# A change to a kernel

A Trainium2 kernel in raw Bass. Each change is traced through the code before it is run; then its result is given, and at the end why.

## The inputs

From the reference program:

~~~python
kernel_name = 'mk_audio_tower_d1_tok_audfeat256_r4_5b3251'
~~~

The reference program's inputs, by name, type and shape:

~~~text
x: float32 [16, 256, 64]
L0_tok_w: float32 [5, 1, 64]
L0_tok_b: float32 [64]
L0_tok_gamma: float32 [64]
L0_tok_beta: float32 [64]
L0_tok_alpha: float32 [64]
L0_attn_rotations: float32 [1, 64, 4, 4]
L0_attn_norm1_g: float32 [64]
L0_attn_norm1_b: float32 [64]
L0_attn_q_w: float32 [64, 64]
L0_attn_kv_w: float32 [64, 128]
L0_attn_norm2_g: float32 [64]
L0_attn_norm2_b: float32 [64]
L0_attn_fc1_w: float32 [64, 256]
L0_attn_fc1_b: float32 [256]
L0_attn_fc2_w: float32 [256, 64]
L0_attn_fc2_b: float32 [64]
L0_ffn_Wr: float32 [64, 8]
L0_ffn_W1s: float32 [64, 256]
L0_ffn_b1s: float32 [256]
L0_ffn_W2s: float32 [256, 64]
L0_ffn_b2s: float32 [64]
L0_ffn_W1p: float32 [8, 64, 256]
L0_ffn_b1p: float32 [8, 256]
L0_ffn_W2p: float32 [8, 256, 64]
L0_ffn_b2p: float32 [8, 64]
~~~

## The kernel

This version passes the check below. Parts that the changes do not touch are left out, as marked.

~~~python
from contextlib import ExitStack
import numpy as np
import concourse.bass as bass
from concourse import mybir
F32 = mybir.dt.float32
F16 = mybir.dt.float16
U32 = mybir.dt.uint32
ALU = mybir.AluOpType
ACT = mybir.ActivationFunctionType
AX = mybir.AxisListType.X
P = 128
C = 64
E = 8
FF = 256
NB, T2 = 16, 256
T = T2 // 2
GN_EPS = 1e-3
LN_EPS = 1e-5
TAPS = 5
HASHES, BUCKETS, HEADS = 4, 8, 8
M = HASHES * BUCKETS
GB = 4
GROUPS = NB // GB
TOK = GB * T
PAIRS = E // 2
CHUNKS = 2 + 2 * E
STEPS = CHUNKS // 2
MASKED = float(2.0 ** 100)
TINY = 1e-30
FULL = 8192.0
STAGE_SLOTS = 18
STAGE_AT = (0, 10, 20, 30)
MOE_RATE = 2
STEP_SLOT = [2 * k + 3 for k in range(STEPS - 1)] + [CHUNKS]
Z_SLOT = [STEP_SLOT[2 + 2 * j] for j in range(PAIRS)]
MBC_SLOT = {4: (0, 1), 5: (2, 3)}
LAST = CHUNKS + 1
MOE_STRIDE = CHUNKS
def schedule():
    order, tick, turn = [], 0, 0
    turns = [[(g, turn - MOE_STRIDE * g) for g in range(GROUPS) if 0 <= turn - MOE_STRIDE * g <= LAST]
             for turn in range(MOE_STRIDE * (GROUPS - 1) + LAST + 1)]
    while turn < len(turns):
        stages = [(g, tick - STAGE_AT[g]) for g in range(GROUPS) if 0 <= tick - STAGE_AT[g] < STAGE_SLOTS]
        order += [("head", g, slot) for g, slot in stages]
        for k in range(MOE_RATE if stages or tick < STAGE_AT[-1] else 1):
            if turn < len(turns) and all(tick >= STAGE_AT[g] + STAGE_SLOTS for g, _ in turns[turn]):
                order += [("moe", g, slot) for g, slot in turns[turn]]
                turn += 1
            if k == 0:
                order += [("stage", g, slot) for g, slot in stages]
        tick += 1
    return order
ORDER = schedule()
def expert(n):
    return (n - 2) // 4 * 2 + (n - 2) % 2
def part(n):
    return (n - 2) // 2 % 2
def columns(sections):
    at, starts = 0, {}
    for name, width in sections:
        starts[name] = at
        at += width
    return starts, at
STEM, N_STEM = columns([("conv_w", TAPS * C), ("conv_b", C), ("gamma", C), ("beta", C), ("alpha", C), ("fc2_b", C)])
EARLY, N_EARLY = columns([
# ... lines 67 to 70 left out
LATE, N_LATE = columns([("w1s", FF), ("w1p", E * FF), ("fc2", 2 * C), ("w2s", 2 * C), ("w2p", E * 2 * C)])
def constants():
# ... lines 73 to 77 left out
    kcol = np.zeros((P, 1), np.float32)
    kcol[C], kcol[C + 1] = MASKED, -MASKED
    return {
        "ident": np.eye(P),
        "fold": np.tile(np.eye(C), (2, 1)),
        "hmask": hmask,
        "vmask": np.concatenate([p // M + 4 * h == chan // 8 for h in range(2)], 1),
        "pri": np.tile(8.0 - np.arange(BUCKETS), (P, 1)),
        "iota": np.tile(np.arange(E), (P, 1)),
# ... lines 87 to 89 left out
def build(nc, xp, stem_d, early_d, late_d, out):
    (WQ, WROT, WFC1, WR, W1S, W1P), NW = (0, 64, 96, 352, 360, 616), 616 + E * FF
    SEGS = [(WQ, C), (WROT, 32), (WFC1, FF), (WR, E), (W1S, FF), (W1P, E * FF)]
    HEAD = 4
    ctx = ExitStack()
    with ctx:
        def sb(name, shape, dt=F32):
            return ctx.enter_context(nc.sbuf_tensor(name, shape, dt))
        def ring(name, shape, dt=F32):
            pair = [sb(f"{name}{k}", shape, dt) for k in range(2)]
            return lambda g: pair[g % 2]
        stem = sb("stem", [P, N_STEM])
        early = sb("early", [P, N_EARLY])
        late = sb("late", [P, N_LATE])
        ident16 = sb("ident16", [P, P], F16)
        sel16 = sb("sel16", [16, PAIRS, P], F16)
# ... lines 106 to 110 left out
        y_all = sb("y_all", [P, NB, C])
        wall = sb("wall", [P, WR])
# ... lines 113 to 122 left out
        gb1 = sb("gb1", [C, C + 1])
        kaug = sb("kaug", [C + 2, C + 1])
        vaug = sb("vaug", [C + 2, C])
# ... lines 126 to 129 left out
        yc = ring("yc", [P, GB, C])
        ysq = ring("ysq", [P, GB, C])
        sqs = ring("sqs", [P, GB])
        gve = ring("gve", [P, GB])
# ... lines 134 to 157 left out
        vbd = ring("vbd", [P, GB, 2, P])
# ... lines 159 to 168 left out
        h2 = ring("h2", [P, GB, C])
        xf = ring("xf", [P, GB, C])
        xs3 = ring("xs3", [P, GB, 2, C], F16)
        xT3 = ring("xT3", [P, TOK], F16)
# ... lines 173 to 186 left out
        def bank(name, shape):
            return ctx.enter_context(nc.psum_tensor(name, shape, F32))
        H = bank("H", [P, 2, 512])
        Y = bank("Y", [P, 2, 512])
        S = bank("S", [P, 2, 512])
        Tb = bank("Tb", [P, 512])
        Ub = bank("Ub", [P, 512])
        U16 = Ub[:, :].bitcast(F16)
        names = """
            x_in0 x_in1 x_in2 x_in3 stem_in early_in late_in static pool_step prep_step
            gained gb1 misc_ps misc consts16 amax_head amax_rest wmax_head wmax_rest scale_head scale_rest
            hi_head hi_rest lo_head lo_rest conv0 conv_rest
            stage_step ysum mean yc ysq sqs var gve grstd vv1 rr1 xhat xh1 xl1 xt1_ps xT1 q_ps qT rot_ps
# ... lines 200 to 204 left out
        s = {n: ctx.enter_context(nc.semaphore(n)) for n in names}
        class Chain:
            def __init__(self, eng, sem):
                self.eng, self.sem, self.n = eng, sem, 0
            def link(self, ins):
                self.n += 1
                ins.then_inc(self.sem, 1)
                self.eng.wait_ge(self.sem, self.n)
        def bc(ap, axis, shape):
            return ap.unsqueeze(axis).to_broadcast(shape)
        def sec(name, n, rows=P):
            return early[0:rows, EARLY[name]:EARLY[name] + n]
        def stem_row(name):
            return bc(stem[:, STEM[name]:STEM[name] + C], 1, [P, GB, C])
        def seg_src(k):
            at, n = SEGS[k]
            if k < 3:
                return wall[:, at:at + n]
            return sec("wr", n) if k == 3 else late[:, LATE["w1s" if k == 4 else "w1p"]:][:, 0:n]
        def late_w(name, *dims):
            return late[:, LATE[name]:LATE[name] + int(np.prod(dims)) * C]
# ... lines 226 to 228 left out
        CW = stem[:, STEM["conv_w"]:STEM["conv_w"] + TAPS * C]
        stored = [s[f"stored{g}"] for g in range(GROUPS)]
        x_in = [s[f"x_in{g}"] for g in range(GROUPS)]
        XROW = xp.shape[1] * C
        block = ctx.enter_context(nc.Block())
        @block.sync
        def _(sp):
            for g in range(GROUPS):
                src = bass.AP(xp.tensor, g * GB * XROW, [[2 * C, P], [XROW, GB], [1, TAPS * C]])
                sp.dma_start(x_taps[:, g, :, :], src).then_inc(x_in[g], 16)
                if g == 0:
                    sp.dma_start(late[:, :], late_d).then_inc(s["late_in"], 16)
            for g in range(GROUPS):
                sp.wait_ge(s["ot"], g + 1)
                sp.dma_start(out[GB * g:GB * g + GB].rearrange("b t c -> t b c"), ot(g)[:, :, :]).then_inc(stored[g], 16)
            for g in range(GROUPS):
                sp.wait_ge(stored[g], 16)
        @block.gpsimd
        def _(pool):
# ... lines 248 to 252 left out
            pool.sem_inc(s["static"], 1)
            def conv_piece(g, k):
                if k == 0:
                    pool.wait_ge(s["stem_in"], 16)
                    pool.wait_ge(x_in[g], 16)
                if k < 5:
                    tap = slice(C * k, C * k + C)
                    chain.link(pool.tensor_tensor(prod[:, :, tap], x_taps[:, g, :, tap], bc(CW[:, tap], 1, [P, GB, C]), ALU.mult))
                elif k < 7:
                    a, b, n = ((0, 128, 128), (0, 64, 64))[k - 5]
                    chain.link(pool.tensor_tensor(prod[:, :, a:a + n], prod[:, :, a:a + n], prod[:, :, b:b + n], ALU.add))
                elif k == 7:
                    chain.link(pool.tensor_tensor(prod[:, :, 0:64], prod[:, :, 0:64], prod[:, :, 256:320], ALU.add))
                else:
                    ins = pool.tensor_tensor(y_all[:, GB * g:GB * g + GB, :], prod[:, :, 0:64], stem_row("conv_b"), ALU.add)
                    ins.then_inc(s["conv_rest"], 1)
                    pool.wait_ge(s["conv_rest"], g)
            def rsqrt(ready, out_ap, in_ap, exponent, done, g):
                pool.wait_ge(s[ready], g + 1)
                pool.tensor_tensor(out_ap, in_ap, exponent, ALU.pow).then_inc(s[done], 1)
            def split_low(xs, full, high, done, g):
                pool.wait_ge(s[high], g + 1)
                pool.tensor_tensor(xs[:, :, 1, :], full, xs[:, :, 0, :], ALU.subtract).then_inc(s[done], 1)
            def moe(g, slot):
                for j in range(PAIRS):
                    if slot == Z_SLOT[j]:
                        if j == 0:
                            pool.wait_ge(s["zsum_init"], g + 1)
                        else:
                            pool.wait_ge(s["zadd"], PAIRS * g + j)
                        pool.wait_ge(s["z"], PAIRS * g + j + 1)
                        pool.tensor_tensor(zsum(g)[:, :], zsum(g)[:, :], zt[:, j % 2, :], ALU.add).then_inc(s["zadd"], 1)
            def stage(g, slot):
                if slot == 3:
# ... lines 287 to 289 left out
                elif slot == 5:
                    split_low(xs1(g), xhat(g)[:, :, 0:C], "xh1", "xl1", g)
                elif slot == 6:
                    chain.link(pool.tensor_tensor(rb(g)[:, :, :], h1(g)[:, :, :], stem_row("fc2_b"), ALU.add))
                elif slot == 12:
                    rsqrt("vv2", rr2(g)[:, :], vv2(g)[:, :], nhalf[:, 0:GB], "rr2", g)
                elif slot == 13:
                    split_low(xs2(g), yhat(g)[:, :, :], "yh", "yl", g)
                elif slot == 14:
                    pool.tensor_tensor(rb(g)[:, :, :], rb(g)[:, :, :], r(g)[:, :, :], ALU.add).then_inc(s["rb"], 1)
                elif slot == 15:
                    rsqrt("vv3", rr3(g)[:, :], vv3(g)[:, :], nhalf[:, 0:GB], "rr3", g)
                elif slot == 16:
                    split_low(xs3(g), xf(g)[:, :, :], "xh3", "xl3", g)
            def maxima(lo, hi, ready, done):
                pool.wait_ge(s[ready], 1)
                pool.partition_all_reduce(w_max[:, lo:hi], w_amax[:, lo:hi], P, bass.bass_isa.ReduceOp.max).then_inc(s[done], 1)
            maxima(0, HEAD, "amax_head", "wmax_head")
            pieces = [(g, k) for g in range(1, GROUPS) for k in range(9)]
            for part_, g, slot in ORDER:
                if part_ == "head":
                    continue
                (moe if part_ == "moe" else stage)(g, slot)
                if part_ == "stage" and pieces:
                    conv_piece(*pieces.pop(0))
                    if g == 0 and slot < 3:
                        conv_piece(*pieces.pop(0))
                        conv_piece(*pieces.pop(0))
                if (part_, g, slot) == ("stage", 0, 8):
                    maxima(HEAD, 6, "amax_rest", "wmax_rest")
        @block.scalar
        def _(act):
            act.dma_start(stem[:, :], stem_d).then_inc(s["stem_in"], 16)
            act.dma_start(early[:, :], early_d).then_inc(s["early_in"], 16)
            def high_parts(lo, hi, scaled, done):
                act.wait_ge(s[scaled], 1)
                for k in range(lo, hi):
                    at, n = SEGS[k]
                    ins = act.activation(w_hi[:, at:at + n], seg_src(k), ACT.Copy, scale=w_scale[:, k:k + 1])
                ins.then_inc(s[done], 1)
            def copy(ready, out_ap, in_ap, done, g):
                act.wait_ge(s[ready], g + 1)
                act.activation(out_ap, in_ap, ACT.Copy).then_inc(s[done], 1)
            def moe(g, slot):
                if slot < CHUNKS:
                    n = CHUNKS * g + slot
                    act.wait_ge(s["mm1"], n + 1)
                    if n >= 4:
                        act.wait_ge(s["mm2"], (n - 4) // 2 + 1)
# ... lines 339 to 357 left out
            def stage(g, slot):
# ... lines 359 to 366 left out
                elif slot == 10:
                    act.wait_ge(s["ssub"], g + 1)
                    act.activation(sexp(g)[:, :, :], sexp(g)[:, :, :], ACT.Exp).then_inc(s["sexp"], 1)
                elif slot == 11:
                    copy("et_ps", eT(g)[:, :, :].rearrange("p a b -> p (a b)"), S[:, :, :].rearrange("p a b -> p (a b)"),
                         "eT", g)
                elif slot == 13:
                    copy("yhat", xs2(g)[:, :, 0, :], yhat(g)[:, :, :], "yh", g)
                elif slot == 16:
                    copy("xf", xs3(g)[:, :, 0, :], xf(g)[:, :, :], "xh3", g)
            def head(g, slot):
                if slot == 6:
                    copy("xt1_ps", xT1(g)[:, :], U16[:, 0:TOK], "xT1", g)
                elif slot == 7:
                    act.wait_ge(s["q_ps"], g + 1)
                    act.activation(qT(g)[0:C, :], S[0:C, 0, :], ACT.Identity, bias=bq[:, 0:1],
                                   scale=inv_q[0:C, 0:1]).then_inc(s["qT"], 1)
                elif slot == 14:
                    copy("xt2_ps", xT2(g)[:, :], U16[:, 0:TOK], "xT2", g)
                elif slot == 15:
                    for c in range(2):
                        act.wait_ge(s["fc1_ps"], 2 * g + c + 1)
                        act.activation(fg(g)[:, c, :], S[:, c, :], ACT.Gelu, bias=bfc1[:, c:c + 1],
                                       scale=w_inv[:, 2:3]).then_inc(s["fg"], 1)
                elif slot == 17:
                    if g >= 2:
                        act.wait_ge(s["mm1"], CHUNKS * (g - 1))
                    copy("xt3_ps", xT3(g)[:, :], U16[:, 0:TOK], "xT3", g)
            for part_, g, slot in ORDER:
                {"head": head, "stage": stage, "moe": moe}[part_](g, slot)
                if (part_, g, slot) == ("stage", 0, 1):
                    high_parts(0, HEAD, "scale_head", "hi_head")
                if (part_, g, slot) == ("stage", 0, 8):
                    high_parts(HEAD, 6, "scale_rest", "hi_rest")
        @block.vector
        def _(dve):
            prep = Chain(dve, s["prep_step"])
            chain = Chain(dve, s["stage_step"])
            mchain = Chain(dve, s["moe_step"])
            def maxima(lo, hi, done):
                for k in range(lo, hi):
                    ins = dve.tensor_reduce(w_amax[:, k:k + 1], seg_src(k), AX, ALU.max, apply_absolute_value=True)
                ins.then_inc(s[done], 1)
            def scales(lo, hi, ready, done):
                dve.wait_ge(s[ready], 1)
                prep.link(dve.tensor_scalar(w_some[:, lo:hi], w_max[:, lo:hi], TINY, None, ALU.max))
                prep.link(dve.tensor_scalar(w_pow[:, lo:hi].bitcast(U32), w_some[:, lo:hi].bitcast(U32), 0x7F800000, None,
                                            ALU.bitwise_and))
                prep.link(dve.tensor_scalar(w_inv[:, lo:hi], w_pow[:, lo:hi], 1.0 / FULL, None, ALU.mult))
                dve.reciprocal(w_scale[:, lo:hi], w_inv[:, lo:hi]).then_inc(s[done], 1)
                dve.wait_ge(s[done], 1)
            def low_parts(lo, hi, high, done):
                dve.wait_ge(s[high], 1)
                for k in range(lo, hi):
                    at, n = SEGS[k]
                    ins = dve.scalar_tensor_tensor(w_lo[:, at:at + n], seg_src(k), w_scale[:, k:k + 1],
                                                   w_hi[:, at:at + n], ALU.mult, ALU.subtract)
                ins.then_inc(s[done], 1)
            def conv_first():
                q = sexp(0)[:, :, :].rearrange("p a m -> p (a m)")
                q = q[:, 0:GB * TAPS * C - GB * C].rearrange("p (b n) -> p b n", b=GB)
                taps = x_taps[:, 0, :, :]
                y = y_all[:, 0:GB, :]
                dve.wait_ge(s["stem_in"], 16)
                dve.wait_ge(x_in[0], 16)
                dve.tensor_tensor(y, taps[:, :, 256:320], bc(CW[:, 256:320], 1, [P, GB, C]), ALU.mult)
                prep.link(dve.tensor_tensor(q, taps[:, :, 0:256], bc(CW[:, 0:256], 1, [P, GB, 4 * C]), ALU.mult))
                dve.tensor_tensor(q[:, :, 0:128], q[:, :, 0:128], q[:, :, 128:256], ALU.add)
                prep.link(dve.tensor_tensor(y, y, stem_row("conv_b"), ALU.add))
                prep.link(dve.tensor_tensor(q[:, :, 0:64], q[:, :, 0:64], q[:, :, 64:128], ALU.add))
                dve.tensor_tensor(y, y, q[:, :, 0:64], ALU.add).then_inc(s["conv0"], 1)
                dve.wait_ge(s["conv0"], 1)
            def stats(k, src, g):
                for b in range(GB):
                    ins = dve.bn_stats(st(g)[:, k, b, :], src[:, b, :])
                chain.link(ins)
                for b in range(GB):
                    ins = dve.bn_aggr(mv(g)[:, k, b, :], st(g)[:, k, b, :])
                chain.link(ins)
            def normalise(k, dst, src, rstd, g):
                for b in range(GB):
                    ins = dve.tensor_scalar(dst[:, b, 0:C], src[:, b, :], mv(g)[:, k, b, 0:1], rstd[:, b:b + 1],
                                            ALU.subtract, ALU.mult)
                return ins
            def moe(g, slot):
# ... lines 452 to 482 left out
                if slot == LAST:
# ... lines 484 to 486 left out
                    dve.tensor_tensor(ot(g)[:, :, :], Y[:, 1, 0:GB * C].rearrange("p (b c) -> p b c", b=GB), h2(g)[:, :, :],
                                      ALU.add).then_inc(s["ot"], 1)
            def stage(g, slot):
                y = y_all[:, GB * g:GB * g + GB, :]
                hashed = [P, GB * HASHES, BUCKETS]
                if slot == 0:
                    if g > 0:
                        dve.wait_ge(s["conv_rest"], g)
                    if g >= 2:
                        dve.wait_ge(s["xT3"], g - 1)
                    dve.tensor_reduce(ysum(g)[:, :], y, AX, ALU.add).then_inc(s["ysum"], 1)
                elif slot == 2:
                    dve.wait_ge(s["ysq"], g + 1)
                    dve.tensor_reduce(sqs(g)[:, :], ysq(g)[:, :, :], AX, ALU.add).then_inc(s["sqs"], 1)
                elif slot == 4:
                    dve.wait_ge(s["grstd"], g + 1)
                    for b in range(GB):
                        ins = dve.scalar_tensor_tensor(yc(g)[:, b, :], yc(g)[:, b, :], grstd(g)[:, b:b + 1],
# ... lines 505 to 534 left out
                elif slot == 9:
# ... lines 536 to 540 left out
                    dve.tensor_tensor(
                        vbd(g)[:, :, :, 0:C], Ub[:, P:P + GB * C].rearrange("p (b c) -> p b c", b=GB).unsqueeze(2).to_broadcast(
                            [P, GB, 2, C]),
                        sec("vmask", 2 * C).rearrange("p (k c) -> p k c", k=2).unsqueeze(1).to_broadcast(
                            [P, GB, 2, C]), ALU.mult).then_inc(s["kvbd"], 1)
                elif slot == 10:
                    dve.wait_ge(s["scores"], g + 1)
                    sc = S[:, :, :].rearrange("p a (b m) -> p (a b) m", m=M)
                    chain.link(dve.tensor_reduce(smax(g)[:, :], sc, AX, ALU.max))
                    dve.tensor_tensor(sexp(g)[:, :, :], sc, bc(smax(g)[:, :], 2, [P, GB * HEADS, M]), ALU.subtract).then_inc(
                        s["ssub"], 1)
                elif slot == 12:
                    dve.wait_ge(s["pv_ps"], g + 1)
                    pv = Tb[:, :].rearrange("p (b c) -> p b c", b=GB)
                    chain.link(dve.reciprocal(rden(g)[:, :, :], pv[:, :, C:2 * C:8]))
                    chain.link(dve.tensor_tensor(
                        r(g)[:, :, :].rearrange("p b (h d) -> p b h d", h=HEADS),
                        pv[:, :, 0:C].rearrange("p b (h d) -> p b h d", h=HEADS),
                        rden(g)[:, :, :].unsqueeze(3).to_broadcast([P, GB, HEADS, 8]), ALU.mult))
                    dve.tensor_tensor(r(g)[:, :, :], r(g)[:, :, :], xa(g)[:, :, :], ALU.add).then_inc(s["r"], 1)
                    dve.wait_ge(s["r"], g + 1)
                    stats(1, r(g), g)
                    dve.tensor_scalar(vv2(g)[:, :], mv(g)[:, 1, :, 1], LN_EPS, None, ALU.add).then_inc(s["vv2"], 1)
                elif slot == 13:
                    dve.wait_ge(s["rr2"], g + 1)
                    normalise(1, yhat(g), r(g), rr2(g), g).then_inc(s["yhat"], 1)
                elif slot == 15:
                    dve.wait_ge(s["fc2_ps"], g + 1)
                    dve.wait_ge(s["rb"], g + 1)
                    dve.tensor_tensor(h2(g)[:, :, :], Tb[:, 0:GB * C].rearrange("p (b c) -> p b c", b=GB), rb(g)[:, :, :],
                                      ALU.add).then_inc(s["h2"], 1)
                    dve.wait_ge(s["h2"], g + 1)
                    stats(2, h2(g), g)
                    dve.tensor_scalar(vv3(g)[:, :], mv(g)[:, 2, :, 1], LN_EPS, None, ALU.add).then_inc(s["vv3"], 1)
                elif slot == 16:
                    dve.wait_ge(s["rr3"], g + 1)
                    normalise(2, xf(g), h2(g), rr3(g), g).then_inc(s["xf"], 1)
            def head(g, slot):
                if slot == 1:
                    dve.wait_ge(s["mean"], g + 1)
                    dve.tensor_tensor(yc(g)[:, :, :], y_all[:, GB * g:GB * g + GB, :], bc(Ub[:, 0:GB], 2, [P, GB, C]),
                                      ALU.subtract).then_inc(s["yc"], 1)
                elif slot == 3:
                    dve.wait_ge(s["var"], g + 1)
                    dve.tensor_scalar(gve(g)[:, :], Tb[:, 0:GB], GN_EPS, None, ALU.add).then_inc(s["gve"], 1)
            conv_first()
            dve.wait_ge(s["early_in"], 16)
            dve.tensor_scalar(gb1[:, 0:C], sec("ident", C, C), sec("g1", 1, C), None, ALU.mult)
            dve.tensor_copy(gb1[:, C:C + 1], sec("b1", 1, C)).then_inc(s["gb1"], 1)
            wrot = wall[:, WROT:WROT + 32].rearrange("p (h k i) -> p h k i", h=HASHES, k=2)
            rot_in = sec("rot", 16).rearrange("p (h i) -> p h i", h=HASHES)
            dve.tensor_scalar(wall[:, WQ:WQ + C], sec("q", C), sec("g1", 1), None, ALU.mult)
            dve.tensor_scalar(wrot[:, :, 0, :], rot_in, sec("g1", 1), None, ALU.mult)
            dve.tensor_scalar(wrot[:, :, 1, :], rot_in, sec("g1", 1), -1.0, ALU.mult, ALU.mult)
            prep.link(dve.tensor_scalar(wall[:, WFC1:WFC1 + FF], sec("fc1", FF), sec("g2", 1), None, ALU.mult))
            maxima(0, HEAD, "amax_head")
            for part_, g, slot in ORDER:
                {"head": head, "stage": stage, "moe": moe}[part_](g, slot)
                if (part_, g) != ("stage", 0):
                    continue
                if slot == 0:
                    scales(0, HEAD, "wmax_head", "scale_head")
                    dve.tensor_scalar(inv_q[:, :], w_inv[:, 0:1], 8.0 ** -0.5, None, ALU.mult)
                    dve.tensor_scalar(inv_r[:, :], w_inv[:, 3:4], 0.5, None, ALU.mult)
                    dve.wait_ge(s["misc_ps"], 1)
                    dve.wait_ge(s["static"], 1)
                    misc = Y[:, 0, :]
                    dve.tensor_copy(kaug[0:C + 1, 0:C], misc[0:C + 1, 0:C])
                    dve.tensor_copy(kaug[C:C + 2, C:C + 1], early[C:C + 2, EARLY["kcol"]:EARLY["kcol"] + 1])
                    dve.tensor_copy(vaug[0:C + 1, :], misc[0:C + 1, C:2 * C])
                    dve.tensor_scalar(bq[:, :], misc[0:C, 128:129], 8.0 ** -0.5, None, ALU.mult)
                    for k, sign in enumerate((1.0, -1.0)):
                        dve.tensor_scalar(brot[:, :, :, k, :], misc[0:1, 130:146].rearrange("p (h i) -> p h i", h=HASHES)
                                          .unsqueeze(1).to_broadcast([1, GB, HASHES, 4]), w_scale[0:1, 1:2], sign,
                                          ALU.mult, ALU.mult)
                    dve.tensor_tensor(bfc1[:, :], misc[:, 146:148], sec("fc1_b", 2), ALU.add).then_inc(s["misc"], 1)
                if slot == 2:
                    dve.tensor_copy(sel16[:, :, :].rearrange("p j k -> p (j k)"), sec("sel", PAIRS * P, 16))
                    for k in range(2):
                        dve.tensor_copy(vbd(k)[:, :, :, C:2 * C], sec("vmask", 2 * C).rearrange("p (k c) -> p k c", k=2)
                                        .unsqueeze(1).to_broadcast([P, GB, 2, C]))
                    dve.tensor_copy(ident16[:, :], sec("ident", P)).then_inc(s["consts16"], 1)
                if slot == 3:
                    low_parts(0, HEAD, "hi_head", "lo_head")
                if slot == 4:
                    dve.wait_ge(s["late_in"], 16)
                    maxima(HEAD, 6, "amax_rest")
                if slot == 8:
                    scales(HEAD, 6, "wmax_rest", "scale_rest")
                if slot == 11:
                    low_parts(HEAD, 6, "hi_rest", "lo_rest")
        @block.tensor
        def _(pe):
            ident = sec("ident", P)
            held = {}
            def take(*banks):
                for b in banks:
                    if b in held:
                        pe.wait_ge(*held[b])
            def lend(b, sem, value):
                held[b] = (s[sem], value)
            def split_product(out_ap, at, n, rhs):
                pe.matmul(out_ap, w_hi[:, at:at + n], rhs, start=True, stop=False)
                return pe.matmul(out_ap, w_lo[:, at:at + n], rhs, start=False, stop=True)
            def transposes(xs, low, done, g):
                take("U")
                pe.wait_ge(s[low], g + 1)
                for b in range(GB):
                    ins = pe.transpose(U16[:, P * b:P * b + P], xs[:, b, :, :].rearrange("p k c -> p (k c)"), ident16[:, :])
                ins.then_inc(s[done], 1)
# ... lines 651 to 799 left out
                elif slot == 16:
                    transposes(xs3(g), "xl3", "xt3_ps", g)
                    lend("U", "xT3", g + 1)
            misc = Y[:, 0, :]
            pe.wait_ge(s["early_in"], 16)
            pe.wait_ge(s["gb1"], 1)
            pe.matmul(misc[0:C + 1, 0:2 * C], gb1[:, :], sec("kv", 2 * C, C), start=True, stop=True)
            pe.matmul(misc[0:C, 128:129], sec("q", C, C), sec("b1", 1, C), start=True, stop=True)
            pe.matmul(misc[0:1, 130:146], sec("b1", 1, C), sec("rot", 16, C), start=True, stop=True)
            for c in range(2):
                ins = pe.matmul(misc[:, 146 + c:147 + c], early[0:C, EARLY["fc1"] + P * c:EARLY["fc1"] + P * c + P],
                                sec("b2", 1, C), start=True, stop=True)
            ins.then_inc(s["misc_ps"], 1)
            pe.wait_ge(s["static"], 1)
            for part_, g, slot in ORDER:
                if (part_, g, slot) == ("stage", 0, 5):
                    pe.wait_ge(s["consts16"], 1)
                    pe.wait_ge(s["misc"], 1)
                    pe.wait_ge(s["lo_head"], 1)
                if (part_, g, slot) == ("moe", 0, 0):
                    pe.wait_ge(s["lo_rest"], 1)
                    pe.wait_ge(s["late_in"], 16)
                if part_ != "head":
                    (moe if part_ == "moe" else stage)(g, slot)
def lay_out(a):
    def both(w):
        return np.tile(w.reshape(C, -1), (2, 1))
    def everywhere(v):
        return np.tile(v.reshape(1, -1), (P, 1))
    def by_feature(w):
        return w.reshape(-1, P, C).transpose(1, 0, 2).reshape(P, -1)
    parts = {
        "conv_w": everywhere(a["L0_tok_w"]), "conv_b": everywhere(a["L0_tok_b"]), "gamma": everywhere(a["L0_tok_gamma"]),
        "beta": everywhere(a["L0_tok_beta"]), "alpha": everywhere(a["L0_tok_alpha"]), "fc2_b": everywhere(a["L0_attn_fc2_b"]),
        "b1p": a["L0_ffn_b1p"].reshape(-1, P).T, "b1s": a["L0_ffn_b1s"].reshape(-1, P).T,
        "fc1_b": a["L0_attn_fc1_b"].reshape(-1, P).T, "b2p": a["L0_ffn_b2p"].reshape(-1, P).T,
        "b2s": np.pad(a["L0_ffn_b2s"], (0, C))[:, None],
        "g1": both(a["L0_attn_norm1_g"]), "b1": both(a["L0_attn_norm1_b"]),
        "g2": both(a["L0_attn_norm2_g"]), "b2": both(a["L0_attn_norm2_b"]),
        "q": both(a["L0_attn_q_w"]), "rot": both(a["L0_attn_rotations"]), "fc1": both(a["L0_attn_fc1_w"]),
        "wr": both(a["L0_ffn_Wr"]), "kv": both(a["L0_attn_kv_w"]),
        "w1s": both(a["L0_ffn_W1s"]), "w1p": both(a["L0_ffn_W1p"].transpose(1, 0, 2)),
        "fc2": by_feature(a["L0_attn_fc2_w"]), "w2s": by_feature(a["L0_ffn_W2s"]), "w2p": by_feature(a["L0_ffn_W2p"]),
        **constants(),
    }
    packed = {name: np.ascontiguousarray(np.concatenate([np.asarray(parts[k], np.float32) for k in starts], 1))
              for name, starts in (("stem", STEM), ("early", EARLY), ("late", LATE))}
    return {"xp": np.pad(a["x"], ((0, 0), (1, 2), (0, 0))), **packed}
def kernel(**inputs):
# ... lines 849 to 853 left out
    for name in ("xp", "stem", "early", "late"):
        arrays[f"in_{name}_dram"] = laid[name]
        aps.append(nc.dram_tensor(f"in_{name}_dram", laid[name].shape, F32, kind="ExternalInput").ap())
    out = nc.dram_tensor("out_0_dram", (NB, T, C), F32, kind="ExternalOutput").ap()
# ... lines 858 to 861 left out
~~~

## The check

Each version is built for the chip and then run in the instruction-level simulator with its race detector on. The run must end, and the outputs must be finite and agree with the reference within bounds. A version can fail by a data race, a semaphore race, a deadlock, NaN or inf, wrong values, a read of memory that it has not written, or a refusal by the build. The simulator fills memory that was never written with NaN and refuses most reads of bytes that still belong to an earlier tile.

## Change 1, to the kernel above

~~~diff
--- before.py
+++ after.py
@@ -28,30 +28,52 @@
 MASKED = float(2.0 ** 100)
 TINY = 1e-30
 FULL = 8192.0
-STAGE_SLOTS = 18
-STAGE_AT = (0, 10, 20, 30)
-MOE_RATE = 2
 STEP_SLOT = [2 * k + 3 for k in range(STEPS - 1)] + [CHUNKS]
 Z_SLOT = [STEP_SLOT[2 + 2 * j] for j in range(PAIRS)]
 MBC_SLOT = {4: (0, 1), 5: (2, 3)}
-LAST = CHUNKS + 1
-MOE_STRIDE = CHUNKS
-def schedule():
-    order, tick, turn = [], 0, 0
-    turns = [[(g, turn - MOE_STRIDE * g) for g in range(GROUPS) if 0 <= turn - MOE_STRIDE * g <= LAST]
-             for turn in range(MOE_STRIDE * (GROUPS - 1) + LAST + 1)]
-    while turn < len(turns):
-        stages = [(g, tick - STAGE_AT[g]) for g in range(GROUPS) if 0 <= tick - STAGE_AT[g] < STAGE_SLOTS]
-        order += [("head", g, slot) for g, slot in stages]
-        for k in range(MOE_RATE if stages or tick < STAGE_AT[-1] else 1):
-            if turn < len(turns) and all(tick >= STAGE_AT[g] + STAGE_SLOTS for g, _ in turns[turn]):
-                order += [("moe", g, slot) for g, slot in turns[turn]]
-                turn += 1
-            if k == 0:
-                order += [("stage", g, slot) for g, slot in stages]
-        tick += 1
-    return order
-ORDER = schedule()
+LAST = CHUNKS + 2
+STAGE_TURNS = {
+    "pe": {0: 0.7, 2: 2.5, 5: 11.8, 6: 13.1, 7: 15.8, 8: 17.2, 9: 18.3, 10: 22.6, 11: 30.2, 12: 33.3, 13: 43.1,
+           14: 44.4, 15: 48.0, 16: 56.0},
+    "act": {1: 1.6, 5: 10.6, 6: 12.4, 7: 15.0, 8: 17.6, 10: 29.1, 11: 32.2, 13: 41.9, 14: 43.7, 15: 46.5, 16: 54.7,
+            17: 56.6},
+    "dve": {0: 0.0, 1: 1.0, 2: 2.0, 3: 2.8, 4: 4.2, 5: 9.6, 6: 14.1, 7: 16.4, 9: 20.4, 10: 26.1, 12: 36.9, 13: 40.9,
+            15: 50.6, 16: 53.8},
+    "pool": {3: 3.1, 4: 7.8, 5: 11.0, 6: 12.0, 12: 39.8, 13: 42.3, 14: 43.2, 15: 52.7, 16: 55.2},
+}
+MOE_TURN = {"pe": 0.0, "act": 0.3, "dve": 0.5, "pool": 0.6}
+STAGE_AT = (0.0, 20.0, 43.0, 66.0)
+MOE_AT = (57.5, 81.0, 104.0, 127.0)
+MOE_PITCH = (1.25, 1.25, 1.25, 0.9)
+CONV_AT = [0.1, 0.2, 4.4, 4.5, 4.6, 4.7] + [12.5 + 1.5 * k for k in range(9 * (GROUPS - 1) - 6)]
+STAGE_BANKS = [(0, "U", "dve", 1), (2, "T", "dve", 3), (5, "U", "act", 6), (6, "T", "dve", 6), (6, "S", "act", 7),
+               (7, "U", "dve", 7), (8, "T", "act", 8), (9, "U", "dve", 9), (10, "S", "dve", 10), (11, "S", "act", 11),
+               (12, "T", "dve", 12), (13, "U", "act", 14), (14, "S", "act", 15), (15, "T", "dve", 15),
+               (16, "U", "act", 17)]
+MOE_BANKS = [(0, "T", "dve", 0), (3, "U", "act", 3), (4, "S", "act", 4), (5, "S", "act", 5)]
+def place():
+    at = {("stage", g, engine, slot): STAGE_AT[g] + x
+          for g in range(GROUPS) for engine, slots in STAGE_TURNS.items() for slot, x in slots.items()}
+    at |= {("moe", g, engine, slot): MOE_AT[g] + MOE_PITCH[g] * slot + x
+           for g in range(GROUPS) for engine, x in MOE_TURN.items() for slot in range(LAST + 1)}
+    while True:
+        held = sorted((at[part, g, "pe", slot], at[part, g, engine, last], bank, part, g)
+                      for part, banks in (("stage", STAGE_BANKS), ("moe", MOE_BANKS))
+                      for g in range(GROUPS) for slot, bank, engine, last in banks)
+        clashes = [(b[0], a[1], *b[3:]) for k, a in enumerate(held) for b in held[k + 1:]
+                   if a[2] == b[2] and a[3:] != b[3:] and b[0] <= a[1]]
+        if not clashes:
+            return at
+        start, free, part, g = min(clashes)
+        for turn, x in at.items():
+            if x >= start and (turn[:2] == (part, g) or part == turn[0] == "moe" and turn[1] > g):
+                at[turn] = x + free - start + 0.05
+PLACED = place()
+def turns(engine):
+    found = [(at, part, g, slot) for (part, g, who, slot), at in PLACED.items() if who == engine]
+    if engine == "pool":
+        found += [(at, "conv", 1 + k // 9, k % 9) for k, at in enumerate(CONV_AT)]
+    return [turn[1:] for turn in sorted(found)]
 def expert(n):
     return (n - 2) // 4 * 2 + (n - 2) % 2
 def part(n):
@@ -191,9 +213,10 @@
         S = bank("S", [P, 2, 512])
         Tb = bank("Tb", [P, 512])
         Ub = bank("Ub", [P, 512])
+        misc = Y[:, 0, :]
         U16 = Ub[:, :].bitcast(F16)
         names = """
-            x_in0 x_in1 x_in2 x_in3 stem_in early_in late_in static pool_step prep_step
+            augmented x_in0 x_in1 x_in2 x_in3 stem_in early_in late_in static pool_step prep_step
             gained gb1 misc_ps misc consts16 amax_head amax_rest wmax_head wmax_rest scale_head scale_rest
             hi_head hi_rest lo_head lo_rest conv0 conv_rest
             stage_step ysum mean yc ysq sqs var gve grstd vv1 rr1 xhat xh1 xl1 xt1_ps xT1 q_ps qT rot_ps
@@ -237,6 +260,8 @@
                 src = bass.AP(xp.tensor, g * GB * XROW, [[2 * C, P], [XROW, GB], [1, TAPS * C]])
                 sp.dma_start(x_taps[:, g, :, :], src).then_inc(x_in[g], 16)
                 if g == 0:
+                    sp.dma_start(early[:, :], early_d).then_inc(s["early_in"], 16)
+                if g == 1:
                     sp.dma_start(late[:, :], late_d).then_inc(s["late_in"], 16)
             for g in range(GROUPS):
                 sp.wait_ge(s["ot"], g + 1)
@@ -304,23 +329,15 @@
             def maxima(lo, hi, ready, done):
                 pool.wait_ge(s[ready], 1)
                 pool.partition_all_reduce(w_max[:, lo:hi], w_amax[:, lo:hi], P, bass.bass_isa.ReduceOp.max).then_inc(s[done], 1)
-            maxima(0, HEAD, "amax_head", "wmax_head")
-            pieces = [(g, k) for g in range(1, GROUPS) for k in range(9)]
-            for part_, g, slot in ORDER:
-                if part_ == "head":
-                    continue
-                (moe if part_ == "moe" else stage)(g, slot)
-                if part_ == "stage" and pieces:
-                    conv_piece(*pieces.pop(0))
-                    if g == 0 and slot < 3:
-                        conv_piece(*pieces.pop(0))
-                        conv_piece(*pieces.pop(0))
-                if (part_, g, slot) == ("stage", 0, 8):
+            for part_, g, slot in turns("pool"):
+                {"conv": conv_piece, "moe": moe, "stage": stage}[part_](g, slot)
+                if (part_, g, slot) == ("conv", 1, 1):
+                    maxima(0, HEAD, "amax_head", "wmax_head")
+                if (part_, g, slot) == ("stage", 0, 6):
                     maxima(HEAD, 6, "amax_rest", "wmax_rest")
         @block.scalar
         def _(act):
             act.dma_start(stem[:, :], stem_d).then_inc(s["stem_in"], 16)
-            act.dma_start(early[:, :], early_d).then_inc(s["early_in"], 16)
             def high_parts(lo, hi, scaled, done):
                 act.wait_ge(s[scaled], 1)
                 for k in range(lo, hi):
@@ -374,8 +391,7 @@
                     copy("yhat", xs2(g)[:, :, 0, :], yhat(g)[:, :, :], "yh", g)
                 elif slot == 16:
                     copy("xf", xs3(g)[:, :, 0, :], xf(g)[:, :, :], "xh3", g)
-            def head(g, slot):
-                if slot == 6:
+                elif slot == 6:
                     copy("xt1_ps", xT1(g)[:, :], U16[:, 0:TOK], "xT1", g)
                 elif slot == 7:
                     act.wait_ge(s["q_ps"], g + 1)
@@ -392,10 +408,22 @@
                     if g >= 2:
                         act.wait_ge(s["mm1"], CHUNKS * (g - 1))
                     copy("xt3_ps", xT3(g)[:, :], U16[:, 0:TOK], "xT3", g)
-            for part_, g, slot in ORDER:
-                {"head": head, "stage": stage, "moe": moe}[part_](g, slot)
+            act.wait_ge(s["early_in"], 16)
+            act.activation(ident16[:, :], sec("ident", P), ACT.Copy)
+            for k in range(2):
+                act.activation(vbd(k)[:, :, :, C:2 * C], sec("vmask", 2 * C).rearrange("p (k c) -> p k c", k=2)
+                               .unsqueeze(1).to_broadcast([P, GB, 2, C]), ACT.Copy)
+            act.activation(sel16[:, :, :].rearrange("p j k -> p (j k)"), sec("sel", PAIRS * P, 16), ACT.Copy).then_inc(
+                s["consts16"], 1)
+            for part_, g, slot in turns("act"):
+                (moe if part_ == "moe" else stage)(g, slot)
                 if (part_, g, slot) == ("stage", 0, 1):
                     high_parts(0, HEAD, "scale_head", "hi_head")
+                    act.wait_ge(s["misc_ps"], 1)
+                    act.wait_ge(s["static"], 1)
+                    act.activation(kaug[0:C + 1, 0:C], misc[0:C + 1, 0:C], ACT.Copy)
+                    act.activation(kaug[C:C + 2, C:C + 1], early[C:C + 2, EARLY["kcol"]:EARLY["kcol"] + 1], ACT.Copy)
+                    act.activation(vaug[0:C + 1, :], misc[0:C + 1, C:2 * C], ACT.Copy).then_inc(s["augmented"], 1)
                 if (part_, g, slot) == ("stage", 0, 8):
                     high_parts(HEAD, 6, "scale_rest", "hi_rest")
         @block.vector
@@ -495,9 +523,15 @@
                     if g >= 2:
                         dve.wait_ge(s["xT3"], g - 1)
                     dve.tensor_reduce(ysum(g)[:, :], y, AX, ALU.add).then_inc(s["ysum"], 1)
+                elif slot == 1:
+                    dve.wait_ge(s["mean"], g + 1)
+                    dve.tensor_tensor(yc(g)[:, :, :], y, bc(Ub[:, 0:GB], 2, [P, GB, C]), ALU.subtract).then_inc(s["yc"], 1)
                 elif slot == 2:
                     dve.wait_ge(s["ysq"], g + 1)
                     dve.tensor_reduce(sqs(g)[:, :], ysq(g)[:, :, :], AX, ALU.add).then_inc(s["sqs"], 1)
+                elif slot == 3:
+                    dve.wait_ge(s["var"], g + 1)
+                    dve.tensor_scalar(gve(g)[:, :], Tb[:, 0:GB], GN_EPS, None, ALU.add).then_inc(s["gve"], 1)
                 elif slot == 4:
                     dve.wait_ge(s["grstd"], g + 1)
                     for b in range(GB):
@@ -575,59 +609,41 @@
                 elif slot == 16:
                     dve.wait_ge(s["rr3"], g + 1)
                     normalise(2, xf(g), h2(g), rr3(g), g).then_inc(s["xf"], 1)
-            def head(g, slot):
-                if slot == 1:
-                    dve.wait_ge(s["mean"], g + 1)
-                    dve.tensor_tensor(yc(g)[:, :, :], y_all[:, GB * g:GB * g + GB, :], bc(Ub[:, 0:GB], 2, [P, GB, C]),
-                                      ALU.subtract).then_inc(s["yc"], 1)
-                elif slot == 3:
-                    dve.wait_ge(s["var"], g + 1)
-                    dve.tensor_scalar(gve(g)[:, :], Tb[:, 0:GB], GN_EPS, None, ALU.add).then_inc(s["gve"], 1)
             conv_first()
-            dve.wait_ge(s["early_in"], 16)
-            dve.tensor_scalar(gb1[:, 0:C], sec("ident", C, C), sec("g1", 1, C), None, ALU.mult)
-            dve.tensor_copy(gb1[:, C:C + 1], sec("b1", 1, C)).then_inc(s["gb1"], 1)
-            wrot = wall[:, WROT:WROT + 32].rearrange("p (h k i) -> p h k i", h=HASHES, k=2)
-            rot_in = sec("rot", 16).rearrange("p (h i) -> p h i", h=HASHES)
-            dve.tensor_scalar(wall[:, WQ:WQ + C], sec("q", C), sec("g1", 1), None, ALU.mult)
-            dve.tensor_scalar(wrot[:, :, 0, :], rot_in, sec("g1", 1), None, ALU.mult)
-            dve.tensor_scalar(wrot[:, :, 1, :], rot_in, sec("g1", 1), -1.0, ALU.mult, ALU.mult)
-            prep.link(dve.tensor_scalar(wall[:, WFC1:WFC1 + FF], sec("fc1", FF), sec("g2", 1), None, ALU.mult))
-            maxima(0, HEAD, "amax_head")
-            for part_, g, slot in ORDER:
-                {"head": head, "stage": stage, "moe": moe}[part_](g, slot)
+            for part_, g, slot in turns("dve"):
+                (moe if part_ == "moe" else stage)(g, slot)
                 if (part_, g) != ("stage", 0):
                     continue
                 if slot == 0:
+                    dve.wait_ge(s["early_in"], 16)
+                    dve.tensor_scalar(gb1[:, 0:C], sec("ident", C, C), sec("g1", 1, C), None, ALU.mult)
+                    dve.tensor_copy(gb1[:, C:C + 1], sec("b1", 1, C)).then_inc(s["gb1"], 1)
+                    wrot = wall[:, WROT:WROT + 32].rearrange("p (h k i) -> p h k i", h=HASHES, k=2)
+                    rot_in = sec("rot", 16).rearrange("p (h i) -> p h i", h=HASHES)
+                    dve.tensor_scalar(wall[:, WQ:WQ + C], sec("q", C), sec("g1", 1), None, ALU.mult)
+                    dve.tensor_scalar(wrot[:, :, 0, :], rot_in, sec("g1", 1), None, ALU.mult)
+                    dve.tensor_scalar(wrot[:, :, 1, :], rot_in, sec("g1", 1), -1.0, ALU.mult, ALU.mult)
+                    prep.link(dve.tensor_scalar(wall[:, WFC1:WFC1 + FF], sec("fc1", FF), sec("g2", 1), None, ALU.mult))
+                    maxima(0, HEAD, "amax_head")
+                if slot == 3:
                     scales(0, HEAD, "wmax_head", "scale_head")
                     dve.tensor_scalar(inv_q[:, :], w_inv[:, 0:1], 8.0 ** -0.5, None, ALU.mult)
                     dve.tensor_scalar(inv_r[:, :], w_inv[:, 3:4], 0.5, None, ALU.mult)
                     dve.wait_ge(s["misc_ps"], 1)
-                    dve.wait_ge(s["static"], 1)
-                    misc = Y[:, 0, :]
-                    dve.tensor_copy(kaug[0:C + 1, 0:C], misc[0:C + 1, 0:C])
-                    dve.tensor_copy(kaug[C:C + 2, C:C + 1], early[C:C + 2, EARLY["kcol"]:EARLY["kcol"] + 1])
-                    dve.tensor_copy(vaug[0:C + 1, :], misc[0:C + 1, C:2 * C])
                     dve.tensor_scalar(bq[:, :], misc[0:C, 128:129], 8.0 ** -0.5, None, ALU.mult)
                     for k, sign in enumerate((1.0, -1.0)):
                         dve.tensor_scalar(brot[:, :, :, k, :], misc[0:1, 130:146].rearrange("p (h i) -> p h i", h=HASHES)
                                           .unsqueeze(1).to_broadcast([1, GB, HASHES, 4]), w_scale[0:1, 1:2], sign,
                                           ALU.mult, ALU.mult)
                     dve.tensor_tensor(bfc1[:, :], misc[:, 146:148], sec("fc1_b", 2), ALU.add).then_inc(s["misc"], 1)
-                if slot == 2:
-                    dve.tensor_copy(sel16[:, :, :].rearrange("p j k -> p (j k)"), sec("sel", PAIRS * P, 16))
-                    for k in range(2):
-                        dve.tensor_copy(vbd(k)[:, :, :, C:2 * C], sec("vmask", 2 * C).rearrange("p (k c) -> p k c", k=2)
-                                        .unsqueeze(1).to_broadcast([P, GB, 2, C]))
-                    dve.tensor_copy(ident16[:, :], sec("ident", P)).then_inc(s["consts16"], 1)
-                if slot == 3:
+                if slot == 4:
                     low_parts(0, HEAD, "hi_head", "lo_head")
-                if slot == 4:
+                if slot == 5:
                     dve.wait_ge(s["late_in"], 16)
                     maxima(HEAD, 6, "amax_rest")
-                if slot == 8:
+                if slot == 7:
                     scales(HEAD, 6, "wmax_rest", "scale_rest")
-                if slot == 11:
+                if slot == 10:
                     low_parts(HEAD, 6, "hi_rest", "lo_rest")
         @block.tensor
         def _(pe):
@@ -800,27 +816,29 @@
                 elif slot == 16:
                     transposes(xs3(g), "xl3", "xt3_ps", g)
                     lend("U", "xT3", g + 1)
-            misc = Y[:, 0, :]
-            pe.wait_ge(s["early_in"], 16)
-            pe.wait_ge(s["gb1"], 1)
-            pe.matmul(misc[0:C + 1, 0:2 * C], gb1[:, :], sec("kv", 2 * C, C), start=True, stop=True)
-            pe.matmul(misc[0:C, 128:129], sec("q", C, C), sec("b1", 1, C), start=True, stop=True)
-            pe.matmul(misc[0:1, 130:146], sec("b1", 1, C), sec("rot", 16, C), start=True, stop=True)
-            for c in range(2):
-                ins = pe.matmul(misc[:, 146 + c:147 + c], early[0:C, EARLY["fc1"] + P * c:EARLY["fc1"] + P * c + P],
-                                sec("b2", 1, C), start=True, stop=True)
-            ins.then_inc(s["misc_ps"], 1)
+            def small_products():
+                pe.wait_ge(s["early_in"], 16)
+                pe.wait_ge(s["gb1"], 1)
+                pe.matmul(misc[0:C + 1, 0:2 * C], gb1[:, :], sec("kv", 2 * C, C), start=True, stop=True)
+                pe.matmul(misc[0:C, 128:129], sec("q", C, C), sec("b1", 1, C), start=True, stop=True)
+                pe.matmul(misc[0:1, 130:146], sec("b1", 1, C), sec("rot", 16, C), start=True, stop=True)
+                for c in range(2):
+                    ins = pe.matmul(misc[:, 146 + c:147 + c], early[0:C, EARLY["fc1"] + P * c:EARLY["fc1"] + P * c + P],
+                                    sec("b2", 1, C), start=True, stop=True)
+                ins.then_inc(s["misc_ps"], 1)
             pe.wait_ge(s["static"], 1)
-            for part_, g, slot in ORDER:
+            for part_, g, slot in turns("pe"):
                 if (part_, g, slot) == ("stage", 0, 5):
                     pe.wait_ge(s["consts16"], 1)
                     pe.wait_ge(s["misc"], 1)
                     pe.wait_ge(s["lo_head"], 1)
+                    pe.wait_ge(s["augmented"], 1)
                 if (part_, g, slot) == ("moe", 0, 0):
                     pe.wait_ge(s["lo_rest"], 1)
                     pe.wait_ge(s["late_in"], 16)
-                if part_ != "head":
-                    (moe if part_ == "moe" else stage)(g, slot)
+                (moe if part_ == "moe" else stage)(g, slot)
+                if (part_, g, slot) == ("stage", 0, 0):
+                    small_products()
 def lay_out(a):
     def both(w):
         return np.tile(w.reshape(C, -1), (2, 1))
~~~

### Trace

1. The diff, hunk by hunk.
 - `schedule()` and `ORDER` go. `STAGE_TURNS`, `STAGE_AT = (0.0, 20.0, 43.0, 66.0)`, `MOE_AT`, `CONV_AT`, bank tables, `place()` and `turns(engine)` give each engine its own program order. `LAST` goes from 19 to 20.
 - `misc = Y[:, 0, :]` becomes common, and semaphore `augmented` is new.
 - The `early` DMA moves from the scalar queue to sync, and `late` goes after `x_in[1]`.
 - Pool walks `turns("pool")`, and the two `maxima` calls move.
 - ACT gets the `head` slots as stage slots, writes `ident16`, the `vbd` mask half and `sel16`, then `kaug` and `vaug` from `misc`.
 - DVE gets slots 1 and 3 in `stage`, and its preparation moves behind slots 0, 3, 4, 5, 7 and 10.
 - PE runs `small_products()` after stage (0,0) and waits on `augmented`.

2. Constants moved to ACT. `act.wait_ge(s["early_in"], 16)` precedes `ident16`, `vbd` and `sel16`. The last one increments `consts16`, and PE waits for it before (stage,0,5). The `vbd` write covers columns C:2C, while DVE slot 9 writes 0:C, so the bytes are disjoint. The broadcast operands have three free dimensions. ScalarE may read and write SBUF here, so these are ordered and legal.

3. The removed `static` wait on DVE. PE now executes `pe.wait_ge(s["static"], 1)` before any product. DVE slot 1 waits for `mean` and the later block waits for `misc_ps`, both from PE after that wait. The order that the DVE wait gave is therefore carried by PE. ACT waits on `static` itself before writing `kaug`.

4. `early` on PE. Formerly `early_in` was waited for before everything; now stage (0,0) runs before `small_products()`. Does slot 0 read `early`? The body of PE's `stage` is left out, so nothing is concluded.

5. `misc` readers. ACT reads `misc[0:C + 1, 0:C]` and `misc[0:C + 1, C:2 * C]` after `misc_ps`. DVE reads `misc[0:C, 128:129]` and others after the same semaphore. Nothing orders ACT's reads against DVE's. The Trainium skill's PSUM page counts two engines reading one bank and quadrant at once as a collision. ACT first does four `high_parts` activations, and DVE first does two small operations, so overlap is a matter of timing. It stays open as a possible fault. Both readers finish before PE reuses Y, since PE waits `misc` and `augmented`.

6. Preparation order across engines. DVE (0,0) is followed by `gb1` and `amax_head`. Pool runs conv (1,0) and (1,1) at 0.1 and 0.2, then `maxima` gives `wmax_head`. DVE (0,3) increments `gve` and then uses `wmax_head`. ACT after (0,1) needs `scale_head`, which DVE gives after slot 3. DVE after slot 4 needs `hi_head`. For the rest segments: `amax_rest` after DVE 5 (9.6), Pool after 6 (12.0), DVE 7 (16.4), ACT after 8 (17.6), DVE after 10 (26.1). No cycle appears among these printed waits.

7. Conv pieces. Group 1 ends at index 8, k = 2: 12.5 + 3.0 = 15.5, before stage 1 at 20. Group 2 ends at k = 11: 29.0, before 43. Group 3 ends at k = 20: 42.5, before 66. `conv_rest` is met in time.

8. The MoE ends. Group 0's DVE LAST is at 57.5 + 25 + 0.5 = 83.0, and group 1's first PE step slot 3 is at 84.75. Group 2's is 129.5, and group 3's slot 3 is 127 + 2.7 = 129.7. The nominal times are in order; the waits in PE's `moe` are left out.

9. Ring reuse waits written for the old schedule. Two remain under `if g >= 2` in the printed lines:
 - ACT slot 17: `if g >= 2: act.wait_ge(s["mm1"], CHUNKS * (g - 1))`. For g = 2 it needs 18, and MoE 0 slot 17 on PE stands at 57.5 + 21.25 = 78.75 against ACT's 99.6. For g = 3 it needs 36, at 102.25 against 122.6. Both are in order.
 - DVE slot 0: `if g >= 2: dve.wait_ge(s["xT3"], g - 1)`. For g = 2 it needs `xT3` >= 1.

10. The second wait, followed with numbers. `xT3` is incremented only by ACT's `copy("xt3_ps", xT3(g)[:, :], U16[:, 0:TOK], "xT3", g)` at slot 17. For g = 0 that is at 56.6. Its inputs run backwards: `xt3_ps` from PE (0,16) at 56.0, which waits `xl3` from Pool (0,16) at 55.2, which waits `xh3` from ACT (0,16) at 54.7, which waits `xf` from DVE (0,16) at 53.8. DVE (0,16) follows DVE (0,15) at 50.6.
 DVE (2,0) is placed at 43.0 + 0.0 = 43.0. The old schedule started group 2 at tick 20, after group 0's 18 slots, so the wait was harmless there. Now DVE's own sorted list has (stage,2,0) at 43.0 ahead of (stage,0,15) at 50.6.

11. Can `place()` move (2,0) behind (0,16)? A clash gives `start` as b's PE time, and only turns with `x >= start` move. Group 2's earliest bank use is PE slot 0 at 43.7. For example, group 0's U use runs 43.1 to 43.7 and meets it, so turns of group 2 from 43.7 on move by about 0.05. DVE (2,0) at 43.0 is below every `start` that group 2 can have, since bank starts are its PE times, and a stage clash of another group does not touch it. MoE clashes move MoE turns only. Group 0 turns can only move later. DVE (2,0) therefore stays at 43.0 and precedes (0,15) in DVE's program.

12. Consequence. The `wait_ge` sits in DVE's single in-order stream, so nothing after it on DVE issues. DVE waits for `xT3` = 1. ACT (0,17) waits for PE (0,16), Pool (0,16) and ACT (0,16), and through them for DVE (0,16), behind the blocked wait. No other increment of `xT3` exists in the printed code, and its counts come from group 0 first. The cycle is closed and independent of timing.
 For g = 3 the same shape holds: (3,0) at 66.0 needs `xT3` >= 2 from group 1, at 76.6 nominally.

13. Weighing. The deadlock of step 12 holds on every schedule. The shared reading of Y bank 0 in step 5 comes earlier in time, but depends on overlap and on whether two reads are reported. Step 4's hidden operand is unknown. The certain fault ranks first: the run is expected to stop with DVE waiting on `xT3` in stage (2,0), while group 0's slots 15 and 16 remain unissued.

Verdict before the run: it deadlocks (chance of passing: 4 in 100).

### Result

The version failed with a data race.

~~~text
PsumBankConflict: PSUM bank conflict (core 0): Activation READ(Y) and the earlier DVE READ(Y) both use PSUM bank 2, partitions 0-31, and nothing orders them: the earlier instruction is DVE instruction #30 and engine Activation is only synchronized with DVE instructions through #24.
Prior Instruction I-732 : DVE TensorTensor out=[dt.float32@bfc1_set:[[2, 128], [1, 2]]] in=[dt.float32@Y_set+146:[[1024, 128], [1, 2]], dt.float32@early_set+18:[[1358, 128], [1, 2]]] op=AluOpType.add  update:S[misc]++1
Current Instruction I-292 : ACT Activation wait:S[static]>=1 out=[dt.float32@kaug_set:[[65, 65], [1, 64]]] in=[dt.float32@Y_set:[[1024, 65], [1, 64]], 0, 1, 0] func=ActivationFunctionType.Copy 
~~~

## Trying a fix

Step 5: ACT's `kaug` read I-292 meets DVE's `bfc1` read I-732, instruction #30, in Y, bank 2; ACT is ordered only through #24. ACT must wait for `misc`. Step 12's `xT3` wait, a likely `rb` overwrite and MoE placed before its `xT3` are mended too.

~~~diff
--- before.py
+++ after.py
@@ -63,4 +63,6 @@
         clashes = [(b[0], a[1], *b[3:]) for k, a in enumerate(held) for b in held[k + 1:]
                    if a[2] == b[2] and a[3:] != b[3:] and b[0] <= a[1]]
+        clashes += [(at["moe", g, "pe", 0], at["stage", g, "act", 17], "moe", g) for g in range(GROUPS)
+                    if at["moe", g, "pe", 0] <= at["stage", g, "act", 17]]
         if not clashes:
             return at
@@ -316,4 +318,6 @@
                     split_low(xs1(g), xhat(g)[:, :, 0:C], "xh1", "xl1", g)
                 elif slot == 6:
+                    if g >= 2:
+                        pool.wait_ge(s["h2"], g - 1)
                     chain.link(pool.tensor_tensor(rb(g)[:, :, :], h1(g)[:, :, :], stem_row("fc2_b"), ALU.add))
                 elif slot == 12:
@@ -420,5 +424,5 @@
                 if (part_, g, slot) == ("stage", 0, 1):
                     high_parts(0, HEAD, "scale_head", "hi_head")
-                    act.wait_ge(s["misc_ps"], 1)
+                    act.wait_ge(s["misc"], 1)
                     act.wait_ge(s["static"], 1)
                     act.activation(kaug[0:C + 1, 0:C], misc[0:C + 1, 0:C], ACT.Copy)
@@ -521,6 +525,4 @@
                     if g > 0:
                         dve.wait_ge(s["conv_rest"], g)
-                    if g >= 2:
-                        dve.wait_ge(s["xT3"], g - 1)
                     dve.tensor_reduce(ysum(g)[:, :], y, AX, ALU.add).then_inc(s["ysum"], 1)
                 elif slot == 1:
@@ -579,4 +581,6 @@
                             [P, GB, 2, C]), ALU.mult).then_inc(s["kvbd"], 1)
                 elif slot == 10:
+                    if g >= 2:
+                        dve.wait_ge(s["xT3"], g - 1)
                     dve.wait_ge(s["scores"], g + 1)
                     sc = S[:, :, :].rearrange("p a (b m) -> p (a b) m", m=M)
~~~

`misc` follows every DVE read of the small products, and DVE needs nothing from ACT between `scale_head` and `misc`. The `xT3` wait at slot 10 comes after group 0's slot 16 in DVE's order; `h2` keeps Pool off `rb` until DVE has read it; the added clash rule puts each MoE after its `xT3` copy. The main risk is a ring buffer in left-out lines that relied on the slot 0 wait, or a left-out wait that fits only the old order. Chance of passing: 62 in 100.

The patched version passed the check.

The run confirms that the ordered `misc` reads and the other mends pass together; the patched version was not run on a chip. The wait on `misc` cures the fault and gives up overlap of ACT's `kaug` and `vaug` copies with DVE's reads. The moved `xT3` wait, the `h2` wait and the MoE rule are untested alone. The MoE rule guesses that PE's left-out `moe` slot 0 needs `xT3`.

## Why change 1 failed

The rule comes from the Trainium skill's PSUM page: accesses of two engines to one bank and quadrant need an order, reads against reads included. Before the change DVE alone read `misc`, in its own stream.

A run on a chip can go wrong: the page measured that ScalarE and VectorE reads of one bank and quadrant that overlap in time raise `PSUM_COLLISION`, and that the colliding readers mostly get wrong data.

The trace in hindsight. Step 5 found the exact pair but left it open as "a matter of timing", and step 13 put it second because it depended "on whether two reads are reported". The page that step 5 cites includes read against read, and the check needs only a missing order. Counting DVE instructions after the `scale_head` increment would have shown it: four reads of `misc` follow, with no wait on ACT for them. They lie in group 0's preparation, ahead of DVE (2,0), so the race is met before the deadlock.

The deadlock of steps 9 to 12 holds on the printed lines: DVE (2,0) at 43.0 waits for `xT3` >= 1, which needs DVE (0,16), nominally at 53.8 and moved only later by `place()`. No run showed it, since the race stopped the version first. In the patched version the wait stands in slot 10, nominally at 69.1 for group 2, and `place()` leaves it behind ACT (0,17).

The example in step 11 is false, though the conclusion that DVE (2,0) stays at 43.0 holds. `min(clashes)` first takes the clash on bank T at 33.3, which moves group 0's turns from there by 0.85. Group 0's use of U then starts at 43.95, inside group 2's use from 43.7 to 44.0, so group 0 moves and not group 2.

To carry over. When work on a PSUM bank is split between engines, check that no two accesses from different engines share a bank and quadrant without an order between them, reads included. Rank such a missing order by its place in the program, not by guessed overlap.
